# A change to a kernel

A Trainium2 kernel in raw Bass. Each change is traced through the code before it is run; then its result is given, and at the end why.

## The kernel

This version passes the check below. Parts that the changes do not touch are left out, as marked.

~~~python
from contextlib import ExitStack
import numpy as np
import concourse.bass as bass
from concourse import mybir
F32 = mybir.dt.float32
BF16 = mybir.dt.bfloat16
I32 = mybir.dt.int32
U32 = mybir.dt.uint32
ALU = mybir.AluOpType
ACT = mybir.ActivationFunctionType
AX = mybir.AxisListType
RMAX = bass.bass_isa.ReduceOp.max
RADD = bass.bass_isa.ReduceOp.add
P = 128
RB = 112
# ... lines 16 to 29 stand in the diff
    n_chunks = -(-n_nodes // CH)
# ... lines 31 to 36 left out
def wait(eng, sem, value):
    if not isinstance(value, int) or value > 0:
        eng.wait_ge(sem, value)
def hold(eng):
    eng.nop(nofuse=True)
class Chain:
    def __init__(self, eng, sem):
        self.eng, self.sem, self.base, self.n = eng, sem, 0, 0
    def begin(self, base):
        self.base, self.n = base, 0
    def step(self, instruction):
        self.n += 1
        instruction.then_inc(self.sem, 1)
        self.eng.wait_ge(self.sem, self.base + self.n)
def gnn_moe(nc, N, E, x, src, dst, W1, b1, W2, b2, gamma1, beta1, gamma2, beta2,
            rw1, rb1, rw2, rb2, ew1, eb1, ew2, eb2, ew3, eb3, out):
    D = x.shape[1]
    KH = D // P
    NX = ew1.shape[0]
    NCH, NG, NT, STRIDE = sizes(N, E)
    STRIDES = NG // STRIDE
    NPAD = NCH * CH
    NBLK = NCH * BPC
# ... lines 60 to 66 stand in the diff
    NHI = NPAD // LOW
    HALF = NHI // 2
    DSTEPS = NG * CPG // DCH
# ... lines 70 to 75 stand in the diff
    ROW = D + 4 + NX + 1
    ROW += ROW % 2
    XR = NPAD + TOK
# ... lines 79 to 93 stand in the diff
    dinv_dram = nc.dram_tensor("dinv_row", (NPAD,), F32, kind="Internal").ap()
    with ExitStack() as ctx:
        def sb(name, shape, dt=F32):
            return ctx.enter_context(nc.sbuf_tensor(name, shape, dt))
        def sem(name):
            return ctx.enter_context(nc.semaphore(name))
# ... lines 100 to 111 stand in the diff
        wconv = sb("wconv", [P, 2, KH, D])
# ... lines 113 to 119 stand in the diff
        ln_part = sb("ln_part", [RB, 3, BPC])
        ln_mean = sb("ln_mean", [RB, NBLK])
        ln_rstd = sb("ln_rstd", [RB, NBLK])
        ln_tmp = sb("ln_tmp", [RB, 3, NBLK])
        dcol = sb("dcol", [RB, NBLK])
        dn = sb("dn", [NBLK, RB])
        wlo = sb("wlo", [P, NT])
        whi = sb("whi", [P, NT])
        w_int = sb("w_int", [P, NT], I32)
# ... lines 129 to 132 left out
        marker = sb("marker", [P, 2, 5])
        win_rows = sb("win_rows", [WIN, 2, D])
        ps = ctx.enter_context(nc.psum_tensor("ps", [P, 8, 512], F32))
# ... lines 136 to 162 left out
        src3 = srcT.bitcast(I32).rearrange("p (g j) -> p g j", j=CPG)
# ... lines 164 to 182 stand in the diff
            for t in range(4):
# ... lines 184 to 189 left out
        class Region:
            def __init__(self, mem, start=0):
                self.mem, self.at = mem, start
            def take(self, parts, *shape):
                n = int(np.prod(shape))
                a = self.mem[0:parts, self.at:self.at + n]
                self.at += n
                assert self.at <= self.mem.shape[1]
                if len(shape) == 1:
                    return a
                names = "abcd"[:len(shape)]
                return a.rearrange(f"p ({' '.join(names)}) -> p {' '.join(names)}", **dict(zip(names, shape)))
# ... lines 202 to 208 stand in the diff
        rw1_sb = old_dinv.take(P, KH, P)
# ... lines 210 to 225 left out
        old_ring, old_tables = Region(ring), Region(tables)
        xrow = [mem.take(RB, B2, ROW) for mem in (old_ring, old_tables, old_dinv, old_dinv)]
# ... lines 228 to 234 stand in the diff
        addr_int = old_tables.take(RB, XBUFS, B2).bitcast(I32)
# ... lines 236 to 256 left out
        def w_of(u, x, m, k, n0, n1):
            at = (0, KH * D, EA)[m] + k * D
# ... lines 259 to 262 left out
        ident_ready, iota_ready, iota_bf_ready = sem("ident_ready"), sem("iota_ready"), sem("iota_bf_ready")
# ... lines 264 to 270 stand in the diff
        high_ready = sem("high_ready")
        dn_turned, root_wanted, root_done = sem("dn_turned"), sem("root_wanted"), sem("root_done")
        stat_x_in, stats_done = sems("stat_x_in", 2), sem("stats_done")
# ... lines 274 to 281 stand in the diff
        agg_done = sem("agg_done")
        x_in_sem = sems("x_in", 4)
        v_ready, v_turned, v_kept = sem("v_ready"), sem("v_turned"), sem("v_kept")
        y_copied = sems("y_copied", 2)
        stored = sems("stored", 4)
        lin_done, lin_scaled, lin_biased = sems("lin_done", 2), sems("lin_scaled", 2), sems("lin_biased", 2)
        bn_var, bn_sd, bn_ready = sem("bn_var"), sem("bn_sd"), sem("bn_ready")
        relu_done, y_ready, y_turned = sem("relu_done"), sem("y_ready"), sem("y_turned")
        xhat_done, zb_done, z_turned, x1_done = sem("xhat_done"), sem("zb_done"), sem("z_turned"), sem("x1_done")
        var_done, sd_done, rstd_ready, x_turned, xfT_done = sem("var_done"), sem("sd_done"), sem("rstd_ready"), sem("x_turned"), sem("xfT_done")
        rh_done, rhT_done, lg_mm, lg_read = sem("rh_done"), sem("rhT_done"), sem("lg_mm"), sem("lg_read")
        sh_done, ex_done, gap_done, e2_done = sem("sh_done"), sem("ex_done"), sem("gap_done"), sem("e2_done")
        xf_done, z_added = sems("xf_done", 2), sem("z_added")
# ... lines 295 to 301 left out
        tiles_known, tile_of_ready, tile_of_turned, rows_in = sem("tiles_known"), sem("tile_of_ready"), sem("tile_of_turned"), sems("rows_in", 2)
# ... lines 303 to 305 left out
        y_biased, y_weighted, ids_ready, added = sem("y_biased"), sem("y_weighted"), sem("ids_ready"), sems("added", 2)
# ... lines 307 to 313 stand in the diff
        def in_pairs(eng, body, last=PAIRS):
# ... lines 315 to 320 left out
        def turned_rows(q):
            return ps[0:RB, 2 * q:2 * q + 2, :].rearrange("p a (b f) -> p (a b) f", b=2)
        def in_fours(eng, body, first=0, last=NCH):
            for t in range(first, 4):
                body(t, t % 4)
            if NCH > 8:
                with eng.Fori(1, NCH // 4 - 1) as i:
                    for q in range(4):
                        body(i * 4 + q, q)
# ... lines 330 to 352 stand in the diff
                stride(g, g - 1)
# ... lines 354 to 358 left out
                stride(g, g)
# ... lines 360 to 366 stand in the diff
            return lin_tmps[isinstance(t, int) and t == STRIDES]
# ... lines 368 to 391 left out
        block = ctx.enter_context(nc.Block())
        @block.sync
        def _(sp):
# ... lines 395 to 440 left out
                v_store(t, t % 4)
# ... lines 442 to 459 stand in the diff
                sp.dma_start(rb1_sb, rb1.rearrange("(p o) -> p o", o=1)).then_inc(router_in, 16)
                sp.dma_start(rw2_sb, rw2).then_inc(router_in, 16)
                sp.dma_start(rb2_sb, rb2.rearrange("(o n) -> o n", o=1).to_broadcast([RB, NX])).then_inc(router_in, 16)
# ... lines 463 to 488 left out
            def tile_load(s, u):
                wait(sp, y_biased, 3 * s - 5 if not isinstance(s, int) or s >= 2 else 0)
                hold(sp)
                at = sp.value_load(tile_int[0:1, 2, bass.ds(s, 1)], min_val=0, max_val=NDUO * XR)
# ... lines 493 to 499 left out
        def _(pool):
# ... lines 501 to 509 left out
# ... lines 510 to 534 stand in the diff
# ... lines 535 to 565 left out
            def put_rows(s, u):
# ... lines 567 to 569 left out
                for b in range(TB):
# ... lines 571 to 573 left out
                    pool.wait_ge(added[u], 16 * TB * half(s, u) + 16 * b + 16)
# ... lines 575 to 577 left out
        def _(act):
# ... lines 579 to 585 stand in the diff
# ... lines 586 to 607 left out
            act.wait_ge(root_wanted, 2)
            act.activation(ln_rstd[:, :], ln_tmp[:, 0, :], ACT.Sqrt).then_inc(root_done, 1)
            def v_keep(t, q):
                act.wait_ge(v_turned, t + 1)
                hold(act)
# ... lines 613 to 637 stand in the diff
# ... lines 638 to 640 left out
                    last.then_inc(lin_biased[layer], 1)
# ... lines 642 to 656 stand in the diff
# ... lines 657 to 663 left out
            def relu(t):
                for k in range(KH):
                    part = acc[:, k, bass.ds(t * CH, CH)]
                    last = act.activation(part, part, ACT.Relu, bias=bn_sc[:, 3, k:k + 1], scale=bn_sc[:, 2, k:k + 1])
                last.then_inc(relu_done, 1)
            def copy_y(t, q):
                act.wait_ge(y_turned, t + 1)
                act.wait_ge(stored[q], 16 * (NCH // 4 + t // 4))
                hold(act)
                act.activation(y_row[q], turned_rows(q), ACT.Copy).then_inc(y_copied[1], 1)
            def relu_and_copy(t, q):
                if not isinstance(t, int) or t + 2 < NCH:
                    relu(t + 2)
# ... lines 677 to 685 left out
            def norm_x(t, u, par):
# ... lines 687 to 689 left out
                for b in range(BPC):
                    at = t * BPC + b
# ... lines 692 to 698 left out
            def norm_x1(p, q):
# ... lines 700 to 702 left out
                for b in range(BPC):
                    at = BPC + b
# ... lines 705 to 773 left out
            def hidden(layer, s, u, x):
                done, used, hT, out_sem = ((l1_done, (l2_done, 4 * s + 2 * x - 2), h1T, h1_act),
# ... lines 776 to 821 left out
        def _(dve):
            chain = Chain(dve, dve_chain)
# ... lines 824 to 830 stand in the diff
            dve.memset(marker[:, 0, 3:4], 0.0).then_inc(edges_ready, 1)
# ... lines 832 to 850 left out
# ... lines 851 to 857 stand in the diff
            for n in range(NT):
# ... lines 859 to 918 left out
            dve.tensor_copy(counted_in, deg_sums[:, 0:NHI]).then_inc(deg_kept, 1)
            dve.wait_ge(late_in, 16 * LATE)
# ... lines 921 to 927 stand in the diff
            step(mean_var(st_late, sum_late, dif_late, m2_late, ln_mean[:, NBLK - LATE_BLOCKS:NBLK],
                          ln_tmp[:, 0, NBLK - LATE_BLOCKS:NBLK], step))
            dve.wait_ge(root_done, 1)
            dve.reciprocal(dg, dg).then_inc(dinv_ready, 1)
# ... lines 932 to 939 left out
            def aggregate(run):
                def sums(at, width):
                    return acc[:, :, bass.ds(at, width)]
# ... lines 943 to 954 stand in the diff
                    dve.wait_ge(win_turned, g + 1 + run * NG)
                    wait(dve, ev_fast, g + run * NG if not isinstance(g, int) or g > 0 else 0)
                    dve.tensor_tensor(sums(w, WIN), sums(w, WIN), ps[:, 2 + u, 0:KH * WIN].rearrange("p (k w) -> p k w", k=KH),
                                      ALU.add).then_inc(ev_fast, 1)
                def general(g):
                    dve.wait_ge(rk_gen[run], g * (NW + 1) + 1)
                    hold(dve)
                    dve.tensor_copy(relk[:, :], relT[:, bass.ds(g * CPG, CPG)]).then_inc(rk_gen[run], 1)
                    with dve.Fori(0, NW) as k:
                        s = g * NW + k
                        dve.wait_ge(rk_gen[run], g * (NW + 1) + k + 2)
                        dve.wait_ge(mm_gen[run], s + 1)
                        hold(dve)
                        for j in range(CPG):
                            last = dve.tensor_scalar(onehot_gen[:, j, :], iota_bf[:, :], relk[:, j:j + 1], None, ALU.is_equal)
                        last.then_inc(oh_gen[run], 1)
                        dve.wait_ge(oh_gen[run], s + 1)
                        dve.tensor_scalar(relk[:, :], relk[:, :], float(GWIN), None, ALU.subtract).then_inc(rk_gen[run], 1)
                        dve.wait_ge(mm_gen[run], s + 2)
                        dve.wait_ge(ev_gen[run], s + 1)
# ... lines 975 to 987 stand in the diff
                    hold(dve)
                    for k in range(KH):
# ... lines 990 to 998 stand in the diff
                        stats(t - 1)
                with dve.If(bad == 0):
                    for u in range(2):
                        make_onehot(u, u)
                    strides(dve, fours, stride_end)
                    dve.wait_ge(ev_fast, NG * (run + 1))
                    dve.memset(marker[:, run, 3:4], 0.0).then_inc(agg_done, 1)
# ... lines 1006 to 1008 left out
                with dve.Else():
                    dve.memset(marker[:, run, 0:1], 0.0).then_inc(mm_gen[run], 1)
                    dve.memset(marker[:, run, 1:2], 0.0).then_inc(ev_gen[run], 1)
                    dve.memset(marker[:, run, 4:5], 0.0).then_inc(rk_gen[run], 1)
                    with dve.Fori(0, NG) as g:
                        general(g)
# ... lines 1015 to 1021 stand in the diff
# ... lines 1022 to 1027 left out
                step(dve.tensor_tensor(bn_sc[:, 2, :], vec[:, 3 * run + 1, :], bn_sc[:, 1, :], ALU.mult))
                step(dve.tensor_tensor(bn_sc[:, 3, :], bn_mv[:, :, 0], bn_sc[:, 2, :], ALU.mult))
                dve.tensor_tensor(bn_sc[:, 3, :], vec[:, 3 * run + 2, :], bn_sc[:, 3, :], ALU.subtract).then_inc(bn_ready, 1)
            dve.wait_ge(dn_turned, 1)
            step(dve.tensor_copy(dcol[:, :], ps[0:RB, 7, 0:NBLK]))
            step(dve.tensor_tensor(dcol[:, :], dcol[:, :], ln_rstd[:, :], ALU.mult))
            def v_rows(t, q):
                rows = v_rows_of(t, q)
                if not isinstance(t, int) or t < EARLY:
                    dve.wait_ge(x_in_sem[q], 16 * (t // 4 + 1))
                    wait(dve, stored[q], 16 * (t // 4))
                    wait(dve, v_turned, t - 3)
# ... lines 1040 to 1043 left out
                for b in range(BPC):
                    at = t * BPC + b
                    last = dve.tensor_scalar(rows[:, b, :], x_rows[:, b, :], ln_mean[:, bass.ds(at, 1)],
                                             dcol[:, bass.ds(at, 1)], ALU.subtract, ALU.mult)
                last.then_inc(v_ready, 1)
# ... lines 1049 to 1062 stand in the diff
                    dve.wait_ge(y_turned, t + 1)
# ... lines 1064 to 1069 stand in the diff
            dve.tensor_scalar(ln_bias, ln_bias, -1.0, None, ALU.mult).then_inc(ln_bias_ready, 1)
            dve.wait_ge(y_turned, NCH)
            aggregate(L2)
# ... lines 1073 to 1137 left out
            def route1(i, q):
                first = xrow[q][:, :, X_BEST]
# ... lines 1140 to 1256 left out
            def keep_ids(s, u):
                dve.wait_ge(e2_done, s + 1)
                hold(dve)
                first, second = weights[:, 0, :], weights[:, 1, :]
# ... lines 1261 to 1318 left out
        def _(pe):
# ... lines 1320 to 1329 stand in the diff
            turn_table(dst_f, 0)
            turn_table(src_f, NT).then_inc(dst_turned, 1)
# ... lines 1332 to 1362 left out
            with pe.If(uncounted == 1):
                for h in range(2):
# ... lines 1365 to 1370 left out
                    for u in range(2):
# ... lines 1372 to 1392 stand in the diff
                    hold(pe)
                    for k in range(KH):
# ... lines 1395 to 1420 stand in the diff
                        last = pe.matmul(ps[:, bank + m, 0:CH], wconv[:, run, k, m * P:(m + 1) * P],
# ... lines 1422 to 1428 left out
                    lin_part(t, KH - 1).then_inc(lin_done[run], 1)
# ... lines 1430 to 1437 stand in the diff
                    lin_begin(t)
                with pe.If(bad == 0):
                    strides(pe, fours, lin_finish, stride_middle)
                    pe.wait_ge(ev_fast, NEAR_END + run * NG)
                    lin_part(STRIDES, 0, last_banks(STRIDES))
                    turn_window(NG - 1, (NG - 1) % 2)
                    lin_part(STRIDES, 1, last_banks(STRIDES)).then_inc(lin_done[run], 1)
                    pe.wait_ge(lin_scaled[run], STRIDES)
                    pe.wait_ge(ev_fast, NG * (run + 1))
# ... lines 1447 to 1455 stand in the diff
                        lin(t)
            pe.wait_ge(dn_in, 32)
            turn(ps[0:RB, 7, 0:NBLK], dn[:, :]).then_inc(dn_turned, 1)
            def v_turn(t, q):
# ... lines 1460 to 1464 left out
                last.then_inc(v_turned, 1)
            in_rows(pe, v_turn)
            pe.wait_ge(consts_in, 16 * NCONST)
            pe.wait_ge(v_kept, NCH)
            aggregate(L1)
            def y_turn(t, q):
                pe.wait_ge(y_ready, t + 1)
                wait(pe, y_copied[q % 2], half(t, q % 2) - 1)
                for b in range(BPC):
                    for k in range(KH):
                        at = (b % 2) * D + k * P
                        last = turn(ps[0:RB, 2 * q + b // 2, at:at + P], acc[:, k, t * CH + b * RB:t * CH + (b + 1) * RB])
                last.then_inc(y_turned, 1)
# ... lines 1478 to 1484 left out
            def turn_z(t, u):
# ... lines 1486 to 1488 left out
                for b in range(BPC):
                    for k in range(KH):
                        at = (b % 2) * D + k * P
# ... lines 1492 to 1508 left out
            def router_logits(t, u):
# ... lines 1510 to 1512 left out
                for b in range(BPC):
                    at = (u * BPC + b) * 8
# ... lines 1515 to 1627 left out
    shape = (n_chunks * CH + P, inputs["x"].shape[1])
# ... lines 1629 to 1632 left out
~~~

## The check

Each version is built for the chip and then run in the instruction-level simulator with its race detector on. The run must end, and the outputs must be finite and agree with the reference within bounds. A version can fail by a data race, a semaphore race, a deadlock, NaN or inf, wrong values, a read of memory that it has not written, or a refusal by the build. The simulator fills memory that was never written with NaN and refuses most reads of bytes that still belong to an earlier tile.

## Change 1, to the kernel above

~~~diff
--- before.py
+++ after.py
@@ -16,14 +16,18 @@
 BPC = 4
 CH = RB * BPC
 EC = P
-CPG = 4
+CPG = 8
 GE = EC * CPG
-WIN = 64
+WIN = 128
 GWIN = 256
 DCH = 16
 TB = 2
 TOK = P * TB
-SLOTS = 8
+RING = 4
+SLOTS = RING * CPG
+STAGE = 16
+QUAD = 4
+STAGE_BUFS = 4
 BIG = float(1 << 20)
 EPS = 1e-5
 def sizes(n_nodes, n_edges):
@@ -60,7 +64,7 @@
     NW = -(-NPAD // GWIN)
     WIDTH = max(NPAD, NW * GWIN)
     WMAX = NPAD - WIN
-    TG = min(NT * P, NG + 32)
+    TG = min(NT * P, NG + 16)
     TAIL = N - (NCH - 1) * CH
     PAIRS = NCH // 2
     LOW = P // 4
@@ -70,6 +74,8 @@
     DBUF, DBASE = 4, 2
     HWIN = 12
     NBASE = DSTEPS // DBASE
+    LEAD = 2
+    TABLE_BANKS = NT * GE // 512
     BASE_GROUPS = NG // NBASE
     LATE = 4 * min(2, NCH // 12, WIDTH // (4 * BPC * (D + 9)))
     EARLY = NCH - LATE
@@ -79,15 +85,15 @@
     SLOPE, MARGIN = 0.98 * N * GE / E, CH // 8
     def line(n):
         return min(float(WMAX), SLOPE * n - MARGIN)
-    CATCH = min(g for g in range(STRIDES) if line(g * STRIDE + CPG) >= (g + 1) * CH)
+    CATCH = min(g for g in range(STRIDES) if line(g * STRIDE + LEAD) >= (g + 1) * CH)
     NEAR_END = min(n for n in range(NG + 1) if n == NG or line(n) >= (STRIDES + 1) * CH)
     DUOS = [(a, b) for a in range(NX) for b in range(a + 1, NX)]
     NDUO = len(DUOS)
     ON_ACT = (NDUO + 1) // 2
     TILES = (NPAD + NDUO * (TOK - 1)) // TOK
-    assert 3 < CATCH < STRIDES - 1 and NCH == STRIDES + 2 and NEAR_END <= NG - CPG
-    assert all(line(g * STRIDE + CPG) >= (g + (g >= CATCH)) * CH for g in range(STRIDES))
-    assert D == 256 and 3 <= STRIDES <= NCH + 1 and PAIRS >= 4 and NPAD % P == 0 and NHI % 4 == 0 and HALF <= GWIN and DSTEPS % DBUF == 0 and 0 < LATE and NCH % 4 == 0 and WIDTH >= LATE * BPC * (D + 9) + 3 * BPC * D and LATE < EARLY // 2 and HALF >= 2 * HWIN and NHI // 4 <= P and NHI + HWIN <= 512 and DSTEPS >= 4 and NBLK <= P and NT <= 4 and 0 < TAIL <= CH and rw1.shape[1] == P and TILES <= P and NX <= 8 and KH * TOK <= 512 and TB * D <= 512
+    assert 3 < CATCH < STRIDES - 1 and NCH == STRIDES + 2 and NEAR_END <= NG - LEAD
+    assert all(line(g * STRIDE + LEAD) >= (g + (g >= CATCH)) * CH for g in range(STRIDES))
+    assert D == 256 and 3 <= STRIDES <= NCH + 1 and PAIRS >= 4 and NPAD % P == 0 and NHI % 4 == 0 and HALF <= GWIN and DSTEPS % DBUF == 0 and 0 < LATE and NCH % 4 == 0 and WIDTH >= LATE * BPC * (D + 9) + 3 * BPC * D and LATE < EARLY // 2 and HALF >= 2 * HWIN and NHI // 4 <= P and NHI + HWIN <= 512 and DSTEPS >= 4 and NBLK <= P and 2 * TABLE_BANKS <= 8 and NG % RING == 0 and (NG * CPG) % (STAGE * STAGE_BUFS) == 0 and 0 < TAIL <= CH and rw1.shape[1] == P and TILES <= P and NX <= 8 and KH * TOK <= 512 and TB * D <= 512
     t_dram = [nc.dram_tensor(f"messages_{n}", (NPAD, D), F32, kind="Internal").ap() for n in (1, 2)]
     routed = nc.dram_tensor("routed_rows", (NDUO * XR + TOK, ROW), F32, kind="Internal").ap()
     w_dram = nc.dram_tensor("window_starts", (NT * P,), I32, kind="Internal").ap()
@@ -100,12 +106,12 @@
         def sems(name, n):
             return [sem(f"{name}{i}") for i in range(n)]
         acc = sb("acc", [P, KH, WIDTH])
-        dinvT = sb("dinvT", [P, WIDTH])
+        spare = sb("spare", [P, WIDTH])
         tables = sb("tables", [P, 2 * max(TG * CPG, KH * 2 * CH)])
         relT = tables[:, 0:TG * CPG]
         srcT = tables[:, TG * CPG:2 * TG * CPG]
-        ring = sb("ring", [P, max(SLOTS * D, 2 * BPC * ROW + KH * CH)])
-        onehot_mem = sb("onehot_mem", [P, CPG * GWIN])
+        ring = sb("ring", [P, 2 * BPC * ROW + KH * CH])
+        z_mem = sb("z_mem", [P, KH * CH])
         rows_mem = sb("rows_mem", [P, 4 * BPC * D])
         xbuf = rows_mem[:, 0:2 * BPC * D].rearrange("p (u b f) -> p u b f", u=2, b=BPC)
         rbuf = rows_mem[:, 2 * BPC * D:4 * BPC * D].rearrange("p (u b f) -> p u b f", u=2, b=BPC)
@@ -113,7 +119,7 @@
         vec = sb("vec", [P, 6, KH])
         ident = sb("ident", [P, P])
         iota_bf = sb("iota_bf", [P, GWIN], BF16)
-        idx_stage = sb("idx_stage", [P, 2, SLOTS], I32)
+        idx_stage = sb("idx_stage", [P, STAGE_BUFS, STAGE], I32)
         relk = sb("relk", [P, CPG])
         wrow = sb("wrow", [1, NT * P], I32)
         bnst = sb("bnst", [P, KH, NCH, 6])
@@ -164,19 +170,23 @@
         srcidx = srcT.bitcast(I32)
         dg = ring[0:NHI // 4, 0:P]
         counted_in = ring[0:LOW, P:P + NHI]
-        slots = ring[:, 0:SLOTS * D].rearrange("p (s f) -> p s f", s=SLOTS)
-        onehot = onehot_mem[:, 0:2 * CPG * WIN].rearrange("p (u j w) -> p u j w", u=2, j=CPG)
-        onehot_gen = onehot_mem[:, :].rearrange("p (j w) -> p j w", j=CPG)
+        slots = spare[:, 0:SLOTS * D].rearrange("p (s f) -> p s f", s=SLOTS)
+        onehot_mem = spare[:, SLOTS * D:SLOTS * D + CPG * GWIN]
+        onehot = onehot_mem.rearrange("p (u j w) -> p u j w", u=2, j=CPG)
+        onehot_gen = onehot_mem.rearrange("p (j w) -> p j w", j=CPG)
+        dinv_all = spare[:, 0:NPAD]
+        dinv_at = SLOTS * D + CPG * GWIN
+        dinv_now, dinv_last = spare[:, dinv_at:dinv_at + CH], [spare[:, dinv_at + n * CH:dinv_at + (n + 1) * CH] for n in (1, 2)]
         lin_tmps = [rbuf[:, u, :, :].rearrange("p b f -> p (b f)")[:, 0:KH * CH].rearrange("p (k n) -> p k n", k=KH) for u in range(2)]
         y_row = [mem[0:RB, n * BPC * D:(n + 1) * BPC * D].rearrange("p (b f) -> p b f", b=BPC)
                  for mem in (ring, rows_mem) for n in range(2)]
         v_row = [buf[0:RB, u, :, :] for buf in (xbuf, rbuf) for u in range(2)]
         LATE_BLOCKS = LATE * BPC
-        x_late = dinvT[0:RB, 0:LATE_BLOCKS * D].rearrange("p (b f) -> p b f", f=D)
-        st_late = dinvT[0:RB, LATE_BLOCKS * D:LATE_BLOCKS * (D + 6)].rearrange("p (b s) -> p b s", s=6)
-        sum_late, dif_late, m2_late = [dinvT[0:RB, LATE_BLOCKS * (D + n):LATE_BLOCKS * (D + n + 1)] for n in (6, 7, 8)]
+        x_late = spare[0:RB, 0:LATE_BLOCKS * D].rearrange("p (b f) -> p b f", f=D)
+        st_late = spare[0:RB, LATE_BLOCKS * D:LATE_BLOCKS * (D + 6)].rearrange("p (b s) -> p b s", s=6)
+        sum_late, dif_late, m2_late = [spare[0:RB, LATE_BLOCKS * (D + n):LATE_BLOCKS * (D + n + 1)] for n in (6, 7, 8)]
         v_early = [mem[0:RB, at:at + BPC * D].rearrange("p (b f) -> p b f", b=BPC)
-                   for mem, at in [(dinvT, LATE_BLOCKS * (D + 9) + n * BPC * D) for n in range(3)] + [(ring, 0)]]
+                   for mem, at in [(spare, LATE_BLOCKS * (D + 9) + n * BPC * D) for n in range(3)] + [(ring, 0)]]
         def v_rows_of(t, q):
             return v_early[q] if not isinstance(t, int) or t < EARLY else x_late[:, (t - EARLY) * BPC:(t - EARLY + 1) * BPC, :]
         def in_rows(eng, body):
@@ -202,7 +212,7 @@
         ln_bias = ln_tmp[:, 1, :]
         B2 = 2 * BPC
         EA, EB = 2 * KH * D + 2 * KH + 1, KH * D + D
-        old_dinv = Region(dinvT)
+        old_dinv = Region(spare)
         x_in = [[xbuf[0:RB, 0, :, :], xbuf[0:RB, 1, :, :]], [old_dinv.take(RB, BPC, D) for _ in range(2)]]
         xhat = [old_dinv.take(RB, BPC, D) for _ in range(2)]
         rhT = old_dinv.take(P, CH)
@@ -228,7 +238,7 @@
         XBUFS = len(xrow)
         X_ID, X_BEST, X_SHIFT, X_RSTD = [slice(D + n, D + n + 1) for n in range(4)]
         X_LOGITS, X_NEXT, X_EXPS = slice(D + 4, D + 4 + NX), slice(D + 4 + NX, D + 5 + NX), slice(D + 4, D + 5 + NX)
-        zb = [old_ring.take(P, KH, CH), Region(onehot_mem).take(P, KH, CH)]
+        zb = [old_ring.take(P, KH, CH), Region(z_mem).take(P, KH, CH)]
         xfT = old_tables.take(P, KH, CH)
         tri_f = old_tables.take(RB, RB)
         iota_pb = old_tables.take(P, B2).bitcast(I32)
@@ -264,7 +274,7 @@
         span_ready, span_all, flag_ready, w_ready = sem("span_ready"), sem("span_all"), sem("flag_ready"), sem("w_ready")
         edges_ready, dst_turned, dst_kept = sem("edges_ready"), sem("dst_turned"), sem("dst_kept")
         rel_ready, tables_turned, tables_ready, src_kept = sem("rel_ready"), sem("tables_turned"), sem("tables_ready"), sem("src_kept")
-        dinv_in = sem("dinv_in")
+        dinv_in, dinv_last_in, dinv_part = sem("dinv_in"), sem("dinv_last_in"), sems("dinv_part", 3)
         deg_onehot, deg_summed, dinv_ready = sem("deg_onehot"), sem("deg_summed"), sem("dinv_ready")
         base_ready, deg_total, deg_checked, deg_flag, deg_kept, dg_turned = [
             sem(n) for n in ("base_ready", "deg_total", "deg_checked", "deg_flag", "deg_kept", "dg_turned")]
@@ -274,8 +284,8 @@
         late_in = sem("late_in")
         row_chain = sem("row_chain")
         dve_chain = sem("dve_chain")
-        got = sems("got", SLOTS)
-        stage_ready, chunks_used = sem("stage_ready"), sem("chunks_used")
+        got = sems("got", SLOTS // QUAD)
+        stage_ready, groups_used = sem("stage_ready"), sem("groups_used")
         oh_fast, ev_fast = sem("oh_fast"), sem("ev_fast")
         win_kept, win_turned = sem("win_kept"), sem("win_turned")
         oh_gen, mm_gen, ev_gen, rk_gen = sems("oh_gen", 2), sems("mm_gen", 2), sems("ev_gen", 2), sems("rk_gen", 2)
@@ -307,7 +317,11 @@
         NCONST = 2 + 6
         NROUTER, NEXPERT = 4, 4 * NX + 2 * KH
         GATHERS = NG * CPG
-        STAGES = GATHERS // SLOTS + 2
+        DINV_FREE = dinv_at // CH
+        DINV_PARTS = [(0, 4), (4, DINV_FREE), (DINV_FREE, NCH)]
+        DINV_WAITS = [0, 4, 4]
+        PER_ROUND = RING * CPG // STAGE
+        STAGES = PER_ROUND * (NG // RING) + 3
         L1, L2 = 0, 1
         def nodes(ap, t):
             return ap[bass.ds(t * CH, CH), :].rearrange("(b p) f -> p b f", p=RB)
@@ -330,23 +344,23 @@
             for t in range(max(NCH - 4, 4), last):
                 body(t, t % 4)
         def strides(eng, fours, finish, begin=None):
-            per = STRIDE // 4
+            per = STRIDE // RING
+            assert per == 2
             def groups(g, at, upto):
                 hold(eng)
-                with eng.Fori(at, upto) as i:
-                    fours(g * per + i)
+                for i in range(at, upto):
+                    fours(g * per + i, i % 2)
             def both(g, t):
                 if begin:
-                    begin(t, g * STRIDE + CPG)
+                    begin(t, g * STRIDE + LEAD)
                 finish(t)
             def stride(g, t):
                 groups(g, 0, per // 2)
                 if begin:
-                    begin(t, g * STRIDE + CPG)
+                    begin(t, g * STRIDE + LEAD)
                 groups(g, per // 2, per)
                 finish(t)
-            fours(0)
-            groups(0, 1, per)
+            groups(0, 0, per)
             for g in range(1, 3):
                 stride(g, g - 1)
             with eng.Fori(3, CATCH) as g:
@@ -360,7 +374,10 @@
             groups(STRIDES - 1, 0, per // 2)
             both(STRIDES - 1, STRIDES - 1)
             groups(STRIDES - 1, per // 2, per)
-        deg_sums = ps[0:LOW, NT, 0:NHI + HWIN]
+        deg_sums = ps[0:LOW, TABLE_BANKS, 0:NHI + HWIN]
+        psflat = ps[:, :, :].rearrange("p b c -> p (b c)")
+        def turned_table(n):
+            return psflat[:, n * GE:(n + 1) * GE].rearrange("p (j g) -> p g j", j=CPG)
         def last_banks(t):
             return 6 if t == STRIDES else 4
         def tmp_of(t):
@@ -442,18 +459,27 @@
             for q in range(4):
                 sp.wait_ge(stored[q], 16 * (NCH // 4))
             dinv_row = dinv_dram.rearrange("(o n) -> o n", o=1)
-            DINV_STEP = 2 * STRIDE * CPG // NCH
-            def dinv_load(t):
-                wait(sp, chunks_used, t * DINV_STEP)
-                sp.dma_start(dinvT[:, bass.ds(t * CH, CH)], dinv_row[:, bass.ds(t * CH, CH)].to_broadcast([P, CH])).then_inc(dinv_in, 16)
+            def dinv_load(run):
+                def load(out, t, done):
+                    sp.dma_start(out, dinv_row[:, bass.ds(t * CH, CH)].to_broadcast([P, CH])).then_inc(done, 16)
+                for n in range(2):
+                    load(dinv_last[n], STRIDES + n, dinv_last_in)
+                load(dinv_now, 0, dinv_in)
+                with sp.Fori(1, STRIDES) as t:
+                    sp.wait_ge(lin_scaled[run], t)
+                    load(dinv_now, t, dinv_in)
             sp.wait_ge(v_turned, NCH)
-            dinv_load(0)
-            with sp.Fori(1, NCH) as t:
-                dinv_load(t)
+            dinv_load(L1)
+            sp.wait_ge(agg_done, 1)
+            for n, (t0, t1) in enumerate(DINV_PARTS):
+                if t1 == NCH:
+                    sp.wait_ge(lin_scaled[L1], NCH)
+                sp.dma_start(dinv_all[:, t0 * CH:t1 * CH], dinv_row[:, t0 * CH:t1 * CH].to_broadcast([P, (t1 - t0) * CH])).then_inc(dinv_part[n], 16)
             def y_store(t, q):
                 sp.wait_ge(y_copied[q % 2], half(t, q % 2) + 1)
                 sp.dma_start(nodes(t_dram[1], t), y_row[q]).then_inc(stored[q], 16)
             in_fours(sp, y_store)
+            dinv_load(L2)
             sp.wait_ge(lin_scaled[1], NCH)
             with nc.allow_non_contiguous_dma(reason="small vectors, one feature a partition"):
                 sp.dma_start(rw1_sb, rw1.rearrange("(k p) n -> p k n", p=P)).then_inc(router_in, 16)
@@ -510,25 +536,27 @@
             pool.wait_ge(deg_total, 1)
             pool.partition_all_reduce(deg_check[0:LOW, 1:2], deg_check[0:LOW, 0:1], LOW, RADD).then_inc(deg_checked, 1)
             def gathers(layer):
-                done = layer * GATHERS
+                pool.wait_ge(v_turned, NCH)
                 for q in range(4):
                     pool.wait_ge(stored[q], 16 * (NCH // 4) * (layer + 1))
-                def gather(i, u, first):
-                    c0 = i * (2 * SLOTS) + u * SLOTS
-                    pool.wait_ge(stage_ready, i * 2 + u + 1 + layer * STAGES)
-                    for s in range(SLOTS):
-                        wait(pool, chunks_used, c0 + s - SLOTS + 1 + done)
-                        hold(pool)
+                def gather(i, n):
+                    block = i * STAGE_BUFS + n
+                    pool.wait_ge(stage_ready, block + 1 + layer * STAGES)
+                    for s in range(STAGE):
+                        c = n * STAGE + s
+                        if c % CPG == 0:
+                            g = i * (STAGE_BUFS * STAGE // CPG) + c // CPG
+                            wait(pool, groups_used, g - RING + 1 + layer * NG)
+                            hold(pool)
                         pool.indirect_dma_start(
-                            out=slots[:, s, :], out_offset=None, in_=t_dram[layer],
-                            in_offset=bass.IndirectOffsetOnAxis(ap=idx_stage[:, u, s:s + 1], axis=0),
-                        ).then_inc(got[s], 16)
-                for u in range(2):
-                    gather(0, u, True)
-                if GATHERS > 2 * SLOTS:
-                    with pool.Fori(1, GATHERS // (2 * SLOTS)) as i:
-                        for u in range(2):
-                            gather(i, u, False)
+                            out=slots[:, c % SLOTS, :], out_offset=None, in_=t_dram[layer],
+                            in_offset=bass.IndirectOffsetOnAxis(ap=idx_stage[:, n, s:s + 1], axis=0),
+                        ).then_inc(got[c % SLOTS // QUAD], 16)
+                for n in range(STAGE_BUFS):
+                    gather(0, n)
+                with pool.Fori(1, GATHERS // (STAGE_BUFS * STAGE)) as i:
+                    for n in range(STAGE_BUFS):
+                        gather(i, n)
             gathers(L1)
             gathers(L2)
             pool.wait_ge(agg_done, 2)
@@ -579,7 +607,7 @@
             act.wait_ge(dst_turned, 1)
             for n in range(NT):
                 ng = min(P, TG - n * P)
-                turned = ps[:, NT + n, :].rearrange("p (j g) -> p g j", j=CPG)
+                turned = turned_table(NT + n)
                 last = act.activation(src3[:, n * P:n * P + ng, :], turned[:, 0:ng, :], ACT.Copy)
             last.then_inc(src_kept, 1)
             unused = rbuf[0:RB, 0, :, :]
@@ -613,25 +641,25 @@
                 act.activation(acc[:, :, bass.ds(t * CH, CH)], ps[:, 2 * q:2 * q + KH, 0:CH], ACT.Copy).then_inc(v_kept, 1)
             in_fours(act, v_keep)
             def aggregate(layer):
-                done = layer * GATHERS
-                def stage(i, u):
-                    wait(act, chunks_used, (i - 1) * (2 * SLOTS) + u * SLOTS + SLOTS + done)
+                def put_indices(block, buf):
+                    if not isinstance(block, int) or block >= STAGE_BUFS:
+                        wait(act, groups_used, (block - STAGE_BUFS + 1) * (STAGE // CPG) + layer * NG)
+                    else:
+                        wait(act, groups_used, layer * NG)
                     hold(act)
-                    act.activation(idx_stage[:, u, :], srcidx[:, bass.ds(i * (2 * SLOTS) + u * SLOTS, SLOTS)],
-                                   ACT.Copy).then_inc(stage_ready, 1)
-                def stages(i):
-                    for u in range(2):
-                        stage(i, u)
+                    act.activation(idx_stage[:, buf, :], srcidx[:, bass.ds(block * STAGE, STAGE)], ACT.Copy).then_inc(stage_ready, 1)
+                def next_indices(i, par, n):
+                    put_indices(i * PER_ROUND + n + 3, (par * PER_ROUND + n + 3) % STAGE_BUFS)
                 def keep_window(g, u):
-                    act.wait_ge(chunks_used, (g + 1) * CPG + done)
+                    act.wait_ge(groups_used, g + 1 + layer * NG)
                     wait(act, win_turned, g - 1 + layer * NG if not isinstance(g, int) or g > 1 else 0)
                     hold(act)
                     act.activation(win_rows[:, u, :], ps[0:WIN, u, 0:D], ACT.Copy).then_inc(win_kept, 1)
-                def fours(i):
-                    for q in range(4):
-                        if q % 2:
-                            stage(i + 1, q // 2)
-                        keep_window(i * 4 + q, q % 2)
+                def fours(i, par):
+                    for q in range(RING):
+                        if q % 2 == 0:
+                            next_indices(i, par, q // 2)
+                        keep_window(i * RING + q, q % 2)
                 def add_bias(t):
                     act.wait_ge(lin_scaled[layer], t + 1)
                     hold(act)
@@ -642,15 +670,17 @@
                 def stride_end(t):
                     if not isinstance(t, int) or t > 0:
                         add_bias(t - 1)
+                for n in range(3):
+                    put_indices(n, n)
                 with act.If(bad == 0):
-                    stages(0)
                     strides(act, fours, stride_end)
                     for t in range(STRIDES - 1, NCH):
                         add_bias(t)
                 with act.Else():
-                    stages(0)
-                    with act.Fori(1, NG // 4 + 1) as i:
-                        stages(i)
+                    with act.Fori(0, NG // (2 * RING)) as i:
+                        for par in range(2):
+                            for n in range(PER_ROUND):
+                                next_indices(i * 2 + par, par, n)
                     with act.Fori(0, NCH) as t:
                         add_bias(t)
                 act.wait_ge(bn_var, layer + 1)
@@ -824,7 +854,7 @@
             step = chain.step
             dve.wait_ge(iota_ready, 1)
             dve.tensor_copy(iota_bf[:, :], iota_i).then_inc(iota_bf_ready, 1)
-            dve.memset(ring[:, SLOTS * D:], 0.0)
+            dve.memset(ring[:, 0:], 0.0)
             dve.wait_ge(edges_in, 32)
             dve.tensor_copy(src_f, src_i)
             step(dve.tensor_copy(dst_f, dst_i))
@@ -851,7 +881,7 @@
             def keep_table(table):
                 for n in range(NT):
                     ng = min(P, TG - n * P)
-                    turned = ps[:, n, :].rearrange("p (j g) -> p g j", j=CPG)
+                    turned = turned_table(n)
                     last = dve.tensor_copy(table[:, n * P:n * P + ng, :], turned[:, 0:ng, :])
                 return last
             dve.wait_ge(dst_turned, 1)
@@ -921,7 +951,7 @@
             for b in range(LATE_BLOCKS // 2):
                 dve.bn_stats(st_late[:, b, :], x_late[:, b, :])
             dve.wait_ge(dg_turned, 1)
-            dve.tensor_scalar(dg, ps[0:NHI // 4, NT + 1, 0:P], 1.0, None, ALU.add).then_inc(root_wanted, 1)
+            dve.tensor_scalar(dg, ps[0:NHI // 4, TABLE_BANKS + 1, 0:P], 1.0, None, ALU.add).then_inc(root_wanted, 1)
             for b in range(LATE_BLOCKS // 2, LATE_BLOCKS):
                 last = dve.bn_stats(st_late[:, b, :], x_late[:, b, :])
             step(last)
@@ -943,12 +973,12 @@
                 def partial(u, width):
                     return ps[:, 2 * u:2 * u + KH, 0:width]
                 def make_onehot(g, u):
-                    for j in range(CPG):
-                        last = dve.tensor_scalar(onehot[:, u, j, 0:WIN], iota_bf[:, 0:WIN],
-                                                 relT[:, bass.ds(g * CPG + j, 1)], None, ALU.is_equal)
-                    last.then_inc(oh_fast, 1)
+                    shape = [P, CPG, WIN]
+                    dve.tensor_tensor(onehot[:, u, :, :], iota_bf[:, 0:WIN].unsqueeze(1).to_broadcast(shape),
+                                      relT[:, bass.ds(g * CPG, CPG)].unsqueeze(2).to_broadcast(shape),
+                                      ALU.is_equal).then_inc(oh_fast, 1)
                 def fast(g, u):
-                    dve.wait_ge(chunks_used, (g + 1) * CPG + run * GATHERS)
+                    dve.wait_ge(groups_used, g + 1 + run * NG)
                     hold(dve)
                     make_onehot(g + 2, u)
                     w = dve.value_load(wrow[0:1, bass.ds(g, 1)], min_val=0, max_val=WMAX)
@@ -975,13 +1005,18 @@
                         hold(dve)
                         dve.tensor_tensor(sums(k * GWIN, GWIN), sums(k * GWIN, GWIN), partial(0, GWIN),
                                           ALU.add).then_inc(ev_gen[run], 1)
-                    dve.memset(marker[:, run, 2:3], 0.0).then_inc(chunks_used, CPG)
+                    dve.memset(marker[:, run, 2:3], 0.0).then_inc(groups_used, 1)
                 def scale(t, bank=4, freed=None):
-                    dve.wait_ge(dinv_in, 16 * NCH)
+                    if isinstance(t, int) and t >= STRIDES:
+                        part = dinv_last[t - STRIDES]
+                        dve.wait_ge(dinv_last_in, 32 * (run + 1))
+                    else:
+                        part = dinv_now
+                        dve.wait_ge(dinv_in, 16 * (t + 1 + run * STRIDES))
+                    part = part.unsqueeze(1).to_broadcast([P, KH, CH])
                     dve.wait_ge(lin_done[run], t + 1)
                     wait(dve, lin_biased[run], t if freed is None else freed)
                     hold(dve)
-                    part = dinvT[:, bass.ds(t * CH, CH)].unsqueeze(1).to_broadcast([P, KH, CH])
                     dve.tensor_tensor(tmp_of(t), ps[:, bank:bank + KH, 0:CH], part, ALU.mult).then_inc(lin_scaled[run], 1)
                 def stats(t, width=CH):
                     dve.wait_ge(lin_biased[run], t + 1)
@@ -990,9 +1025,9 @@
                         last = dve.bn_stats(bnst[:, k, bass.ds(t, 1), :].rearrange("p o s -> p (o s)"),
                                             acc[:, k, bass.ds(t * CH, width)])
                     return last
-                def fours(i):
-                    for q in range(4):
-                        fast(i * 4 + q, q % 2)
+                def fours(i, par):
+                    for q in range(RING):
+                        fast(i * RING + q, q % 2)
                 def stride_end(t):
                     scale(t)
                     if not isinstance(t, int) or t > 0:
@@ -1015,7 +1050,10 @@
                     dve.wait_ge(ev_gen[run], NG * NW + 1)
                     dve.memset(marker[:, run, 3:4], 0.0).then_inc(agg_done, 1)
                     scale(0)
-                    with dve.Fori(1, NCH) as t:
+                    with dve.Fori(1, STRIDES) as t:
+                        stats(t - 1)
+                        scale(t)
+                    for t in range(STRIDES, NCH):
                         stats(t - 1)
                         scale(t)
                 step(stats(NCH - 1, TAIL))
@@ -1049,14 +1087,19 @@
             in_rows(dve, v_rows)
             dve.wait_ge(consts_in, 16 * NCONST)
             dve.wait_ge(v_kept, NCH)
+            for q in range(4):
+                dve.wait_ge(stored[q], 16 * (NCH // 4))
             aggregate(L1)
             def scale_y(t):
                 dve.wait_ge(relu_done, t + 1)
                 hold(dve)
                 part = acc[:, :, bass.ds(t * CH, CH)]
-                dve.tensor_tensor(part, part, dinvT[:, bass.ds(t * CH, CH)].unsqueeze(1).to_broadcast([P, KH, CH]),
+                dve.tensor_tensor(part, part, dinv_all[:, bass.ds(t * CH, CH)].unsqueeze(1).to_broadcast([P, KH, CH]),
                                   ALU.mult).then_inc(y_ready, 1)
             def scale_and_copy(t, q):
+                for n in (1, 2):
+                    if isinstance(t, int) and t + 1 == DINV_WAITS[n]:
+                        dve.wait_ge(dinv_part[n], 16)
                 if not isinstance(t, int) or t + 1 < NCH:
                     scale_y(t + 1)
                 if q % 2 == 0:
@@ -1064,6 +1107,7 @@
                     dve.wait_ge(stored[q], 16 * (NCH // 4 + t // 4))
                     hold(dve)
                     dve.tensor_copy(y_row[q], turned_rows(q)).then_inc(y_copied[0], 1)
+            dve.wait_ge(dinv_part[0], 16)
             scale_y(0)
             in_fours(dve, scale_and_copy)
             step(dve.tensor_tensor(ln_bias, ln_mean[:, :], ln_rstd[:, :], ALU.mult))
@@ -1320,10 +1364,10 @@
             def turn(out, in_, last_sem=None):
                 n = in_.shape[0]
                 return pe.transpose(out, in_, ident[0:n, 0:n])
-            def turn_table(table, bank):
+            def turn_table(table, first):
                 for n in range(NT):
                     for j in range(CPG):
-                        last = turn(ps[:, bank + n, j * P:(j + 1) * P], table[:, n, j * P:(j + 1) * P])
+                        last = turn(psflat[:, (first + n) * GE + j * P:(first + n) * GE + (j + 1) * P], table[:, n, j * P:(j + 1) * P])
                 return last
             pe.wait_ge(ident_ready, 2)
             pe.wait_ge(edges_ready, 1)
@@ -1372,21 +1416,21 @@
                         deg_product(h, DSTEPS - 2 + u, u, final=u == 1)
             pe.wait_ge(deg_kept, 1)
             for c in range(4):
-                last = pe.matmul(ps[0:NHI // 4, NT + 1, c * LOW:(c + 1) * LOW], counted_in.rearrange("p (h c) -> p c h", c=4)[:, c, :],
+                last = pe.matmul(ps[0:NHI // 4, TABLE_BANKS + 1, c * LOW:(c + 1) * LOW], counted_in.rearrange("p (h c) -> p c h", c=4)[:, c, :],
                                  ident[0:LOW, 0:LOW], start=True, stop=True)
             last.then_inc(dg_turned, 1)
             pe.wait_ge(flag_ready, 1)
             pe.wait_ge(tables_ready, 1)
             bad = pe.value_load(bad_int[0:1, 0:1], min_val=0, max_val=1)
             def aggregate(run):
-                done = run * GATHERS
                 def product(j, s):
                     for k in range(KH):
                         last = pe.matmul(ps[:, k, 0:GWIN], slots[:, s, k * P:(k + 1) * P], onehot_gen[:, j, :],
                                          start=j == 0, stop=j == CPG - 1)
                     return last
                 def landed(s, use):
-                    pe.wait_ge(got[s], 16 * (use + done // SLOTS + 1))
+                    if s % QUAD == 0:
+                        pe.wait_ge(got[s // QUAD], 16 * QUAD * (use + run * (NG // RING) + 1))
                 def turn_window(g, u):
                     pe.wait_ge(win_kept, g + 1 + run * NG)
                     wait(pe, ev_fast, g - 1 + run * NG if not isinstance(g, int) or g > 1 else 0)
@@ -1395,26 +1439,26 @@
                         last = turn(ps[:, 2 + u, k * WIN:(k + 1) * WIN], win_rows[:, u, k * P:(k + 1) * P])
                     last.then_inc(win_turned, 1)
                 def fast(i, q):
-                    g, u = i * 4 + q, q % 2
+                    g, u = i * RING + q, q % 2
                     pe.wait_ge(oh_fast, g + 1 + run * (NG + 2))
                     for j in range(CPG):
-                        s = (q * CPG + j) % SLOTS
-                        landed(s, i * 2 + (q * CPG + j) // SLOTS)
-                        pe.matmul(ps[0:WIN, u, 0:D], onehot[:, u, j, 0:WIN], slots[:, s, :],
-                                  start=j == 0, stop=j == CPG - 1).then_inc(chunks_used, 1)
+                        landed(q * CPG + j, i)
+                        last = pe.matmul(ps[0:WIN, u, 0:D], onehot[:, u, j, 0:WIN], slots[:, q * CPG + j, :],
+                                         start=j == 0, stop=j == CPG - 1)
+                    last.then_inc(groups_used, 1)
                     if not isinstance(g, int) or g > 0:
                         turn_window(g - 1, 1 - u)
-                def general(i, u):
-                    g = i * 2 + u
+                def general(i, q):
+                    g = i * RING + q
                     for j in range(CPG):
-                        landed(u * CPG + j, i)
+                        landed(q * CPG + j, i)
                     hold(pe)
                     with pe.Fori(0, NW) as k:
                         s = g * NW + k
                         pe.wait_ge(oh_gen[run], s + 1)
                         pe.wait_ge(ev_gen[run], s + 1)
                         for j in range(CPG):
-                            last = product(j, u * CPG + j)
+                            last = product(j, q * CPG + j)
                         last.then_inc(mm_gen[run], 1)
                 def lin_part(t, m, bank=4):
                     for k in range(KH):
@@ -1430,8 +1474,8 @@
                 def lin(t):
                     lin_begin(t)
                     lin_finish(t)
-                def fours(i):
-                    for q in range(4):
+                def fours(i, par):
+                    for q in range(RING):
                         fast(i, q)
                 def stride_middle(t, groups_kept):
                     pe.wait_ge(ev_fast, groups_kept + run * NG)
@@ -1447,9 +1491,9 @@
                     lin_part(STRIDES + 1, 0, last_banks(STRIDES + 1))
                     lin_part(STRIDES + 1, 1, last_banks(STRIDES + 1)).then_inc(lin_done[run], 1)
                 with pe.Else():
-                    with pe.Fori(0, NG // 2) as i:
-                        for u in range(2):
-                            general(i, u)
+                    with pe.Fori(0, NG // RING) as i:
+                        for q in range(RING):
+                            general(i, q)
                     pe.wait_ge(agg_done, run + 1)
                     lin(0)
                     with pe.Fori(1, NCH) as t:
~~~

### Trace

1. Inventory, in diff order.
 - Constants: CPG 8, GE 1024, WIN 128, RING 4, SLOTS 32, STAGE 16, four index buffers, TG slack 16, LEAD 2, TABLE_BANKS.
 - Memory: `dinvT` becomes `spare`, holding slots, one-hots and small dinv buffers. `ring` loses its slot term; `onehot_mem` becomes `z_mem`.
 - Semaphores: `dinv_last_in`, `dinv_part`, `groups_used`, `got` per four slots.
 - `strides` unrolls its inner rounds. Tables turn through `psflat`.
 - SP streams dinv chunks. Pool gathers in blocks of 16. ACT stages indices.
 - DVE: one-hots by one `tensor_tensor`, `memset(ring[:, 0:])`, new `scale`, split Else loop, `dinv_part` waits.
 - PE: one increment a group, general path in rounds of four.

2. Sizes. `sizes` is partly left out. The asserts leave a narrow range: NBLK <= 128 gives NCH <= 32. NCH = 24 gives WIDTH 10752 and LATE 8, needing 8*4*265+3072 = 11552, so it was already refused. Take NCH = 28 as a consistent example: STRIDES 26, STRIDE 8, NG 208, NT 2, TG 224. NCH 20 would make spare too small, but before the change NT <= 4 with GE 512 and an unseen STRIDE do not settle N. `assert per == 2` also rests on the unseen STRIDE.

3. Does `spare` hold everything? Slots are 0..8191, one-hots 8192..10239, `dinv_now` 10240..10687, `dinv_last` 10688..11583. WIDTH is 12544, so it fits. SBUF totals: `onehot_mem` 1024 floats to `z_mem` 896, idx_stage 16 to 64 words, TG*CPG unchanged at 4*(416+32) = 8*(208+16). No growth.

4. PSUM tables. `turned_table(n)` is columns n*1024..n*1024+1023, read as j*128+g. `turn_table` writes `(first + n) * GE + j * P`, the same place, and each 128-column output stays in one bank. Dst is banks 0..3, src 4..7. `deg_sums` is bank 4 and dg bank 5, the same banks as the former NT = 4 gives. Closed for these sizes.

5. Who still owns `spare` when L1 begins? `v_early` reaches 8480+3072 = 11552, over slots, one-hots and dinv buffers. SP has `stored[q]` and `v_turned` NCH before loading; Pool waits for both; DVE waits `v_kept` NCH, which follows `v_turned`, and adds the `stored` waits. All readers, PE and store DMAs, are covered.

6. Index staging. Blocks 0,1,2 go to buffers 0,1,2; round i adds blocks 2i+3 and 2i+4. With par = i%2 the buffer is (2par+n+3)%4 = block%4. Block 4 waits groups_used 2, the two groups of block 0. Middle block 43 waits 80, exactly block 39's end. The last block, 106, reads columns up to 1711, inside TG*CPG = 1792. Published blocks per layer: 3+2*52 = 107 = STAGES. Could ACT wait before feeding PE? Round i first waits 4i while blocks through 2i+2 are published, enough for groups through 4i+5. No cycle.

7. Gathers. Block n, s gives c = 16n+s; i=0 covers groups 0..7. Group 4 waits groups_used 1 before overwriting slots 0..7. Group 207 waits 204. Layer 2 group 0 waits 205 = group 204 used. Fine. Each `got` collects four DMAs, 64 a round, and PE waits 64*(use+1+52*run) at j = 0 and j = 4. The Trainium skill's DMA page warns that increments from two transfers in flight may fill a shared count. Here only the full four are awaited, and the next round's four are held back by `groups_used`, so no foreign increment can fill it.

8. One-hots. `tensor_tensor` takes iota [P,1→8,128] bf16 and relT [P,8,1→128] fp32, both SBUF, start partition 0. The iota values are below 128, exact. Output [P,8,128] fits one of two 1024-column halves. make_onehot(g+2) waits groups_used g+1, which PE increments on group g's last matmul; the skill's TensorE page says matmuls complete in program order, so the first seven are done too.

9. Windows. Out is ps[0:128,u,0:256]; ACT copies 128 rows; the transposes are 128x128 into bank 2+u. PE rewrites bank u for g+2 only after `turn_window(g)` waited `win_kept` g+1. Bank 2+u waits `ev_fast` g-1. At the middle of stride g, PE has turned windows through 8g+2, so ev_fast 8g+2 is reachable. With 12500 nodes and 200000 edges, NEAR_END about 194 is below 206; the assert allows up to 206. At the end ev_fast NG follows the last turn. Closed.

10. Streaming dinv. Chunk 0 raises dinv_in to 16; `scale(0)` reads, lin_scaled 1 releases chunk 1, target 32. The last streamed, t = 25, needs 416; L2's first needs 432. Never two in flight. t = 26, 27 use `dinv_last`, awaited at 32 and 64. SP then has no other duty L1 needs.

11. `dinv_all`. DINV_FREE = 10240//448 = 22. Parts 0 and 1 cover columns below 9856 and wait `agg_done`, incremented after `ev_fast` NG and behind the surplus one-hots on DVE's FIFO. Part 2 covers 9856..12543, over dinv buffers, and waits lin_scaled NCH. DVE waits part 0 before `scale_y(0)` and both others at t = 3 before `scale_y(4)`. Does L2 overwrite it early? The last `y_copied` implies y_turned and y_ready NCH, so all reads are done. Gathers wait for the second `stored` count.

12. Late tenants. `xrow` in `spare` has padding columns, formerly written by the whole dinv row. `dinv_all` writes all NPAD columns, so they are not NaN. `ring` is zeroed whole and holds 8*ROW+896, exactly its two takes. Whether some left-out early buffer lies in ring's first 2048 columns is not printed.

13. General path. DVE now calls `scale(STRIDES)` with an int, so `tmp_of` selects `lin_tmps[1]`. ACT's Else uses `Fori(0, NCH)`, and a loop value selects `lin_tmps[0]`, if add_bias uses `tmp_of`, whose line is left out. That would give wrong values in chunk 26, only when bad is 1. With edges sorted by destination a group spans about 60 nodes against 128, so the branch would be unused; input order is not printed. Its indices otherwise close: 26*2*2+3 = 107 blocks.

14. Forecast. The riskiest new access on the fast branch is the dinv reload over one-hots and streamed buffers, closed by `sp.wait_ge(lin_scaled[L1], NCH)` and `agg_done`. The residual risks are the general branch's temporary mismatch and hidden sizes. A pass is expected.

Verdict before the run: it passes the check (chance of passing: 81 in 100).

### Result

The version passed the check. It also gave the right result on a Trainium2 chip.

## Why change 1 passed

A near version failed with a data race:

~~~text
RaceCondition: Single-core race (core 0)
WRITE(spare) without proper synchronization with prior op READ(spare) that updates stored0 to 80, but this WRITE only waited on stored0 >= 64. The prior op is SDMA packets on HWDGE queue of SP (qSPDynamicHW) engines 0,1,2,3,4,5,6,7,8,9,10,11,12,13,14,15 (#79 on engine 0).
Prior Instruction I-225 :  SP DMACopy wait:S[v_ready]>=17 out=[dt.float32@messages_1_set+1835008:[[256, 112], [28672, 4], [1, 256]]] in=[dt.float32@spare_set+8480:[[12544, 112], [256, 4], [1, 256]]] queue=qSPDynamicHW mode=Copy oob_is_err=True cce_op=AluOpType.bypass single_packet=False ant_dge_precooked=True  update:S[stored0]+=16
[cut]
~~~

From that version to this one (the hunks that bear on the fault; 11 others are left out):

~~~diff
--- before.py
+++ after.py
@@ -971,6 +975,7 @@
                 def make_onehot(g, u):
                     shape = [P, CPG, WIN]
-                    dve.tensor_tensor(onehot[:, u, :, :], iota_ps.unsqueeze(1).to_broadcast(shape),
-                                      relT[:, bass.ds(g * CPG, CPG)].unsqueeze(2).to_broadcast(shape), ALU.is_equal).then_inc(oh_fast, 1)
+                    dve.tensor_tensor(onehot[:, u, :, :], iota_bf[:, 0:WIN].unsqueeze(1).to_broadcast(shape),
+                                      relT[:, bass.ds(g * CPG, CPG)].unsqueeze(2).to_broadcast(shape),
+                                      ALU.is_equal).then_inc(oh_fast, 1)
                 def fast(g, u):
                     dve.wait_ge(groups_used, g + 1 + run * NG)
@@ -1084,14 +1088,27 @@
             dve.wait_ge(consts_in, 16 * NCONST)
             dve.wait_ge(v_kept, NCH)
+            for q in range(4):
+                dve.wait_ge(stored[q], 16 * (NCH // 4))
             aggregate(L1)
-            def copy_y(t, q):
+            def scale_y(t):
+                dve.wait_ge(relu_done, t + 1)
+                hold(dve)
+                part = acc[:, :, bass.ds(t * CH, CH)]
+                dve.tensor_tensor(part, part, dinv_all[:, bass.ds(t * CH, CH)].unsqueeze(1).to_broadcast([P, KH, CH]),
+                                  ALU.mult).then_inc(y_ready, 1)
+            def scale_and_copy(t, q):
+                for n in (1, 2):
+                    if isinstance(t, int) and t + 1 == DINV_WAITS[n]:
+                        dve.wait_ge(dinv_part[n], 16)
+                if not isinstance(t, int) or t + 1 < NCH:
+                    scale_y(t + 1)
                 if q % 2 == 0:
                     dve.wait_ge(y_turned, t + 1)
                     dve.wait_ge(stored[q], 16 * (NCH // 4 + t // 4))
                     hold(dve)
-                    for b in range(BPC):
-                        last = dve.tensor_scalar(y_row[q][:, b, :], turned_rows(q)[:, b, :], dnode[:, bass.ds(t * BPC + b, 1)], None, ALU.mult)
-                    last.then_inc(y_copied[0], 1)
-            in_fours(dve, copy_y)
+                    dve.tensor_copy(y_row[q], turned_rows(q)).then_inc(y_copied[0], 1)
+            dve.wait_ge(dinv_part[0], 16)
+            scale_y(0)
+            in_fours(dve, scale_and_copy)
             step(dve.tensor_tensor(ln_bias, ln_mean[:, :], ln_rstd[:, :], ALU.mult))
             dve.tensor_scalar(ln_bias, ln_bias, -1.0, None, ALU.mult).then_inc(ln_bias_ready, 1)
~~~

The weakest place is the handover of `spare` from the message rows to the first one-hots. The printed width 12544 gives 28 chunks. `v_early[0]` covers columns 8480 to 9503; `onehot[:, 0, :, :]` covers 8192 to 9215. The passing version puts

`for q in range(4):`
`    dve.wait_ge(stored[q], 16 * (NCH // 4))`

before `aggregate(L1)`, so DVE waits for 112 on each.

The near version lacks those two lines. Its message names the read: SP's store of chunk 16, waiting `v_ready` 17, source `spare` at 8480, destination offset 1835008 = 16*448*256. It raises `stored0` to 80. The write's instruction is cut off; it is likely the first `make_onehot(0, 0)` on DVE. The printed DVE wait `wait(dve, stored[q], 16 * (t // 4))` reaches 64 at chunk 16, the bound reported. `dve.wait_ge(v_kept, NCH)` proves that PE's turning and ACT's copy are over, but not the store that reads the same rows.

The rule comes from the message and from the Trainium skill's DMA page: the DMA's full completion count, not a partial one, shows that it has ended. `spare` may be rewritten only after every reader, the store included, is awaited.

The trace in hindsight. Step 5 decided it: it named the `stored` waits on DVE, the lines whose absence makes the near version race. One statement in it is false: `v_early` lies "over slots, one-hots and dinv buffers". Within `spare` it holds 8480 to 11551, while the slots end at 8191; `x_late`, 32*256 = 8192 columns, lies over the slots.

Step 2's example of 28 chunks is confirmed by the width 12544. Step 9's "NEAR_END about 194" rests on an edge count that is not printed. Step 12 leaves early tenants of `ring` open; the pass and the right result on the chip settle them only for the inputs that were run.

Step 13's doubt, the differing `lin_tmps` in the general branch, rests on a left-out line of `add_bias`. The passing version keeps those lines; whether that branch is affected is not run as far as shown.

To carry over. When one-hots or gather slots move into memory that earlier held rows being stored, check that each new writer waits for the store DMAs' last completion count, not only for the compute engines that also read those rows.
